# A change to a kernel

A Trainium2 kernel in raw Bass. Each change is traced through the code before it is run; then its result is given, and at the end why.

## The inputs

The reference program's inputs, by name, type and shape:

~~~text
L0_attn_x: float32 [2, 1024, 128]
L0_attn_W_q: float32 [128, 128]
L0_attn_W_k: float32 [128, 128]
L0_attn_W_v: float32 [128, 128]
L0_attn_W_o: float32 [128, 128]
L0_ffn_ln_gamma: float32 [128]
L0_ffn_ln_beta: float32 [128]
L0_ffn_fc1_q: int32 [128, 512]
L0_ffn_fc1_scales: float32 [1, 512]
L0_ffn_fc1_bias: float32 [512]
L0_ffn_fc2_q: int32 [512, 128]
L0_ffn_fc2_scales: float32 [4, 128]
L0_ffn_fc2_bias: float32 [128]
L1_attn_ln_gamma: float32 [128]
L1_attn_ln_beta: float32 [128]
L1_attn_Wq: float32 [128, 128]
L1_attn_bq: float32 [128]
L1_attn_Wk: float32 [128, 128]
L1_attn_bk: float32 [128]
L1_attn_Wv: float32 [128, 128]
L1_attn_bv: float32 [128]
L1_attn_Wo: float32 [128, 128]
L1_attn_bo: float32 [128]
L1_attn_mu: float32 [1, 1, 1, 1]
L1_ffn_w_gate: int32 [384, 128]
L1_ffn_w_up: int32 [384, 128]
L1_ffn_w_down: int32 [128, 384]
L2_attn_norm1_g: float32 [128]
L2_attn_norm1_b: float32 [128]
L2_attn_qkv_w: float32 [384, 128]
L2_attn_proj_w: float32 [128, 128]
L2_attn_proj_b: float32 [128]
L2_attn_norm2_g: float32 [128]
L2_attn_norm2_b: float32 [128]
L2_attn_fc1_w: float32 [512, 128]
L2_attn_fc1_b: float32 [512]
L2_attn_fc2_w: float32 [128, 512]
L2_attn_fc2_b: float32 [128]
L2_ffn_gate_w: float32 [16, 128]
L2_ffn_gate_bias: float32 [16]
L2_ffn_gate_proj: float32 [16, 176, 128]
L2_ffn_up_proj: float32 [16, 176, 128]
L2_ffn_down_proj: float32 [16, 128, 176]
L2_ffn_shared_gate_w: float32 [352, 128]
L2_ffn_shared_up_w: float32 [352, 128]
L2_ffn_shared_down_w: float32 [128, 352]
L3_attn_Wq: float32 [128, 128]
L3_attn_bq: float32 [128]
L3_attn_Wk: float32 [128, 128]
L3_attn_bk: float32 [128]
L3_attn_Wv: float32 [128, 128]
L3_attn_bv: float32 [128]
L3_attn_Wo: float32 [128, 128]
L3_attn_bo: float32 [128]
L3_ffn_Wr: float32 [128, 8]
L3_ffn_br: float32 [8]
L3_ffn_W1: float32 [8, 128, 512]
L3_ffn_b1: float32 [8, 512]
L3_ffn_W2: float32 [8, 512, 128]
L3_ffn_b2: float32 [8, 128]
~~~

## The kernel

This version passes the check below. Parts that the changes do not touch are left out, as marked.

~~~python
import concourse.bass as bass
from concourse import mybir
from contextlib import ExitStack
F32 = mybir.dt.float32
BF16 = mybir.dt.bfloat16
F32R = mybir.dt.float32r
I32 = mybir.dt.int32
ALU = mybir.AluOpType
ACT = mybir.ActivationFunctionType
AX = mybir.AxisListType
P = 128
D = 128
B = 2
S = 1024
# ... lines 15 to 17 left out
NC = TOK // CH
# ... lines 19 to 24 left out
QH = S // CH
# ... lines 26 to 42 left out
E3, F3 = 8, 512
# ... lines 44 to 51 left out
def sandwich(nc, x, w, cols, rows, rope, fc1q, fc2q, s2row, l1int, l2fc, r2w, r2b, moe2,
             r3b, moe3a, moe3b, consts, out):
    ctx = ExitStack()
    with ctx:
# ... lines 56 to 62 left out
        with nc.sbuf_tensor("SHARED", [P, NARENA + TOK], F32) as shared:
# ... lines 64 to 244 left out
        def dve_edge(dve, own, e, before=lambda c: None):
# ... lines 246 to 326 left out
        A = {}
# ... lines 328 to 1138 left out
        def pe_ffn_down(pe, n, w2, hid, bias, c):
            pe.wait_ge(A[n, "f_act"], 4 * c + 4)
            for i in range(TPC):
                pe_y(pe, TPC * c + i, [(hid[c % 2][:, m, i * P:i * P + P], w2[:, m * D:m * D + D])
# ... lines 1143 to 2036 left out
                else:
                    dve.wait_ge(A[5, "sg"], i + 1)
                    gate = SG5[i % 2]
                dve.wait_ge(A[5, "um"], i + 1)
                dve.tensor_tensor(up_bank5(i), gate, up_bank5(i), ALU.mult).then_inc(A[5, "p"], 1)
                c1, r1 = divmod(i + 1, R2)
                if i + 1 < N5 and r1 >= SHARED5 and not gate_on_pool5(c1, r1):
                    gate5(dve, i + 1)
                dve_beside_moe5(dve, own, c, r)
            rest(N5 - 1)
        def dve_beside_moe5(dve, own, c, r):
            if c == 0 and r == 0:
                dve_x(dve, own, edges[5], 2)
            if c == 0 and r == 1:
                dve_x(dve, own, edges[5], 3)
            if c == 0 and r == 12:
                dve_route5_a(dve, own, 1)
            if c == 0 and r == 15:
                dve_route5_b(dve, own, 1)
            if c == 0 and r == 18:
                dve_route5_c(dve, own, 1)
            if c == 0 and r == 21:
                dve_route5_d(dve, own, 1)
            if c and r == (12 if c == 3 else 5):
                dve_y(dve, own, edges[6], c - 1)
            if c and r == (14 if c == 3 else 6):
                dve_x(dve, own, edges[6], c - 1)
            if c in (1, 2) and r == 15:
                dve_lin_features(dve, c - 1, 0)
            if c in (1, 2) and r == 18:
                dve_lin_features(dve, c - 1, 1)
            if c == 2 and r == 20:
                dve_lin_kv(dve, 0)
            if c == 3 and r == 0:
                dve_y(dve, own, edges[7], 0)
            if c == 3 and r == 1:
                dve_y(dve, own, edges[7], 1)
            if c == 3 and r == 2:
                dve_x(dve, own, edges[7], 0)
            if c == 3 and r == 3:
                dve_x(dve, own, edges[7], 1)
            if c == 3 and r == 10:
                dve_logits7(dve, 0)
                dve_logits7(dve, 1)
            if c == 3 and r == 11:
                dve_route7_a(dve, own, 0)
            if c == 3 and r == 13:
                dve_route7_b(dve, own, 0)
            if c == 3 and r == 15:
                dve_route7_b2(dve, own, 0)
            if c == 3 and r == 17:
                dve_route7_c(dve, own, 0)
        def pool_moe5(pool, pw):
            for i in range(N5):
                c, r = divmod(i, R2)
                if gate_on_pool5(c, r):
                    if not gate_on_pool5(c, r - 1) and i > SHARED5:
                        pool.wait_ge(A[5, "t"], weighted(i))
                    gate5(pool, i)
                pool_beside_moe5(pw, c, r)
        def pool_beside_moe5(pw, c, r):
            if c and r == (13 if c == 3 else 6):
                pool_y(pw, edges[6], c - 1)
            if c and r == (15 if c == 3 else 7):
                pool_x(pw, edges[6], c - 1)
            if c == 3 and r in (1, 2):
                pool_y(pw, edges[7], r - 1)
            if c == 3 and r in (3, 4):
                pool_x(pw, edges[7], r - 3)
        def pool_from_moe5(pool, pw):
            pool.wait_ge(late_in[3], 16 * N_LATE[3])
            pool_split7(pool, 0)
            pool_rest_of_h(pool, 7, 0)
            pool_rest_of_h(pool, 7, 1)
            pool_split7(pool, 1)
            pool_y(pw, edges[6], 3)
            pool_x(pw, edges[6], 3)
            pool.wait_ge(late_in[4], 16 * N_LATE[4])
            pool_split7(pool, 2)
            pool_split7(pool, 3)
# ... lines 2117 to 2139 stand in the diff
            k = slice(e * F3, e * F3 + F3)
            pool_split_weights(pool, 7, W7[0, e], M3A[:, k], M3AH[:, k], M3AL[:, k])
        def pool_split7_down(pool, e):
            k = slice(e * F3, e * F3 + F3)
# ... lines 2144 to 2150 stand in the diff
        LAG7 = 4
        RING7 = LAG7 + 1
        HM7 = (0, 1, 2, 5)
        GE7 = [spare[:, 512 * i:512 * i + 512] for i in range(4)] + [arena(2560, 512)]
        HG7 = [rounded(512 * i, 512) for i in range(RING7)]
        HL7 = [work_rounded(512 * i, 512) for i in (0, 1, 2, 3, 9)]
        YE7 = [work(2048 + 512 * i, 512) for i in range(2)]
        CA7 = work(3072, 512)
        CB7 = work(3584, 512)
        CC7 = work(4096, 512)
        ACC7 = arena(11776, TOK)
        M7 = E3 * 4
        N7 = M7 * NC
        def grid7(i, e):
            at = S + D + i * KT * E3
            return QSF[:, at:at + KT * e].rearrange("p (t e) -> p t e", e=e)
        SC7, SEL7, U7, V7, W7_, BEST7, MX7 = [grid7(i, E3) for i in range(6)] + [grid7(6, 2)]
        def pe_logits7(pe, c):
            pe.wait_ge(h_ready, edges[7].n_x(c))
            for t in tiles(c):
                at = t % TPC * E3
                ins = pe.matmul(bank(6 + c % QH, at, at + E3), tile(XH, t), R3W, start=True, stop=True)
            ins.then_inc(A[7, "lg"], 1)
        def dve_logits7(dve, c):
            dve.wait_ge(A[7, "lg"], c + 1)
            k = slice(c % QH * TPC, c % QH * TPC + TPC)
            dve.tensor_tensor(SC7[:, k], bank(6 + c % QH, 0, TPC * E3).rearrange("p (t e) -> p t e", e=E3),
                              R3B.unsqueeze(1).broadcast_to([P, TPC, E3]), ALU.add).then_inc(A[7, "lgs"], 1)
        def dve_route7_a(dve, own, b):
            dve.wait_ge(A[7, "lgs"], QH * b + QH)
            own.link(dve.tensor_reduce(out=MX7[:, :, 0:1], in_=SC7, axis=AX.X, op=ALU.max))
            dve.tensor_tensor(SC7, SC7, MX7[:, :, 0:1].broadcast_to([P, KT, E3]), ALU.subtract)\
               .then_inc(A[7, "sc"], 1)
        def dve_route7_b(dve, own, b):
            dve.wait_ge(A[7, "sc2"], 2 * b + 1)
            own.link(dve.tensor_reduce(out=MX7[:, :, 0:1], in_=SC7, axis=AX.X, op=ALU.add))
            own.link(dve.reciprocal(MX7[:, :, 1:2], MX7[:, :, 0:1]))
            own.link(dve.tensor_tensor(SC7, SC7, MX7[:, :, 1:2].broadcast_to([P, KT, E3]), ALU.mult))
            dve_top_k(dve, own, SC7, E3, 2, SEL7, BEST7, (U7, V7, W7_), KT)
        def dve_route7_b2(dve, own, b):
            dve_top_k_ties(dve, own, SC7, E3, 2, SEL7, BEST7, (U7, V7, W7_), KT)
            dve.tensor_tensor(SC7, SC7, BEST7[:, :, 0:1].broadcast_to([P, KT, E3]), ALU.subtract)\
               .then_inc(A[7, "sc"], 1)
        def dve_route7_c(dve, own, b):
            dve.wait_ge(A[7, "sc2"], 2 * b + 2)
            own.link(dve.tensor_tensor(SEL7, SEL7, SC7, ALU.mult))
            own.link(dve.tensor_reduce(out=MX7[:, :, 0:1], in_=SEL7, axis=AX.X, op=ALU.add))
            own.link(dve.reciprocal(MX7[:, :, 1:2], MX7[:, :, 0:1]))
            for h in range(QH):
                k = slice(h * TPC, h * TPC + TPC)
                ins = dve.tensor_tensor(CW7[b][:, :, h], SEL7[:, k], MX7[:, k, 1:2].broadcast_to([P, TPC, E3]), ALU.mult)
            ins.then_inc(A[7, "cw"], 1)
        def act_route7(act, b, i):
            flat = SC7.rearrange("p t e -> p (t e)")
            act.wait_ge(A[7, "sc"], 2 * b + i + 1)
            act.activation(flat, flat, ACT.Exp).then_inc(A[7, "sc2"], 1)
        def pe_turn_weights7(pe, b):
            pe.wait_ge(A[7, "cw"], b + 1)
            for k in range(TPC):
                ins = pe.transpose(bank(6, k * P, k * P + P)[0:QH * E3], CW7[b][:, k].rearrange("p h e -> p (h e)"),
                                   ident[:, :])
            ins.then_inc(A[7, "cwT"], 1)
        def act_turn_weights7(act, b):
            act.wait_ge(A[7, "cwT"], b + 1)
            if b:
                act.wait_ge(A[5, "wx"], 16 * (B + b))
            act.activation(WT7, bank(6)[0:QH * E3], ACT.Copy).then_inc(A[7, "cwTs"], 1)
        def sp_weights_out7(sp, b):
            sp.wait_ge(A[7, "cwTs"], b + 1)
            sp.dma_start(wx7[QH * E3 * b:QH * E3 * (b + 1)], WT7).then_inc(A[5, "wx"], 16)
            sp.wait_ge(A[5, "wx"], 16 * (B + b + 1))
        def sp_weights7(sp, n):
            slot = n % len(WB7)
            if n >= len(WB7):
                sp.wait_ge(A[7, "cc"], n - len(WB7) + 1)
            sp.dma_start(WB7[slot], wx7[n:n + 1].broadcast_to([P, CH])).then_inc(w5_in[SEM7[slot]], 16)
        def weights_landed7(n):
            slot = n % len(WB7)
            stage5 = [len(owners(j)) for k in range(NC) for j in range(SHARED5, R2)][SEM7[slot]::len(WB5)]
            return w5_in[SEM7[slot]], 16 * (sum(stage5) + n // len(WB7) + 1)
        def summed(n):
            c, e = divmod(n, E3)
            return (E3 - 1) * c + e
        def pe_moe7(pe):
            pe.wait_ge(A[7, "cwTs"], 1)
            pe_turn_y(pe, edges[6], 3, OT5, A[5, "ot"], NC)
            def second(i):
                n, k = divmod(i, 4)
                m = i % M7
                e = n % E3
                if k == 0 and n >= 2:
                    pe.wait_ge(A[7, "ye"], n - 1)
                at = slice(m * D, m * D + D)
                if raw7(i):
                    pe.wait_ge(A[7, "ge"], i + 1)
                    pe.matmul(bank(3 + n % 2), M3B[:, at], GE7[i % RING7], start=k == 0, stop=k == 3)\
# ... lines 2247 to 2253 stand in the diff
            for i in range(N7 + LAG7):
                c, m = divmod(i, M7)
                if i < N7:
                    if m == 0:
                        pe.wait_ge(A[7, "htl"], c + 1)
                    if c == 0 and m % 4 == 0:
                        pe.wait_ge(A[7, "w"], W7[0, m // 4] + 1)
                    if i >= len(HM7):
                        pe.wait_ge(A[7, "ge"], i - len(HM7) + 1)
                    at = slice(m * P, m * P + P)
                    pe_parts(pe, bank(HM7[i % len(HM7)]), (M3AH[:, at], M3AL[:, at]), (chunk(hR, c), chunk(HTL[7], c)),
                             True, True).then_inc(A[7, "hm"], 1)
                if LAG7 <= i < N7 + LAG7:
                    second(i - LAG7)
                pe_beside_moe7(pe, c, m)
            pe_turn_y(pe, edges["end"], 3, ACC7, A[7, "acc"], summed(E3 * NC - 1))
        def pe_beside_moe7(pe, c, m):
            if c == 0 and m == 4:
                pe_lin_features(pe, 2, 0)
            if c == 0 and m == 9:
                pe_lin_features(pe, 2, 1)
            if c == 0 and m == 11:
                pe.wait_ge(A[6, "vf"], 5)
                pe_turn_x(pe, edges[6], 3)
            if c == 0 and m == 14:
                pe_lin_features(pe, 3, 0)
            if c == 0 and m == 18:
                pe_lin_features(pe, 3, 1)
            if c == 0 and m == 23:
                pe_lin_kv(pe, 1)
            if c == 0 and m == 26:
                pe_lin_out(pe, 1)
            if c == 0 and m == 31:
                pe_lin_proj(pe, 1)
            if c == 1 and m == 11:
                pe_turn_x(pe, edges[7], 2)
            if c == 1 and m == 12:
                pe_turn_x(pe, edges[7], 3)
            if c == 1 and m == 16:
                pe_logits7(pe, 2)
                pe_logits7(pe, 3)
            if c == 1 and m == 30:
                pe_turn_weights7(pe, 1)
            if c == 2 and m == 14:
                pe.wait_ge(A[7, "cwTs"], 2)
                pe_turn_y(pe, edges["end"], 0, ACC7, A[7, "acc"], summed(E3 - 1))
            if c == 2 and m == 18:
                pe_turn_y(pe, edges["end"], 1, ACC7, A[7, "acc"], summed(2 * E3 - 1))
            if c == 3 and m == 14:
                pe.wait_ge(x_sum, edges["end"].n_y(0))
                pe_turn_y(pe, edges["end"], 2, ACC7, A[7, "acc"], summed(3 * E3 - 1))
        def act_moe7(act):
            for i in range(N7 + 5):
                c, m = divmod(i, M7)
                if i < N7:
                    act.wait_ge(A[7, "hm"], i + 1)
                    if i >= RING7:
                        if raw7(i - RING7):
                            act.wait_ge(A[7, "w2"], i - RING7 + 1)
                        else:
                            act.wait_ge(A[7, "lo"], hidden_split7(i - RING7))
                    act.activation(GE7[i % RING7], bank(HM7[i % len(HM7)]), ACT.Gelu, bias=col("eb1", m)).then_inc(A[7, "ge"], 1)
                if 1 <= i < N7 + 1 and not raw7(i - 1):
                    n = i - 1
                    act.wait_ge(A[7, "ge"], n + 1)
                    if n >= RING7:
                        act.wait_ge(A[7, "w2"], n - RING7 + 1)
                    act.activation(HG7[n % RING7], GE7[n % RING7], ACT.Copy).then_inc(A[7, "hi"], 1)
                if i % 4 == 0 and 8 <= i:
                    n = (i - 8) // 4
                    act.wait_ge(A[7, "w2"], 4 * n + 4)
                    if n >= 2:
                        act.wait_ge(A[7, "cb"], n - 1)
                    act.activation(YE7[n % 2], bank(3 + n % 2), ACT.Identity, bias=col("eb2", n % E3))\
                       .then_inc(A[7, "ye"], 1)
                act_beside_moe7(act, c, m)
        def act_beside_moe7(act, c, m):
            if c == 0 and m == 5:
                act_lin_features(act, 2, 0)
            if c == 0 and m == 10:
# ... lines 2334 to 2352 left out
        def dve_moe7(dve, own):
# ... lines 2354 to 2378 left out
            for i in range(N7 + 9):
                c, m = divmod(i, M7)
                if i < N7 and not raw7(i):
                    dve.wait_ge(A[7, "hi"], hidden_split7(i))
                    if i >= RING7:
                        dve.wait_ge(A[7, "w2"], i - RING7 + 1)
# ... lines 2385 to 2808 left out
~~~

## The check

Each version is built for the chip and then run in the instruction-level simulator with its race detector on. The run must end, and the outputs must be finite and agree with the reference within bounds. A version can fail by a data race, a semaphore race, a deadlock, NaN or inf, wrong values, a read of memory that it has not written, or a refusal by the build. The simulator fills memory that was never written with NaN and refuses most reads of bytes that still belong to an earlier tile.

## Change 1, to the kernel above

~~~diff
--- before.py
+++ after.py
@@ -2117,23 +2117,29 @@
             pool.wait_ge(late_in[5], 16 * N_LATE[5])
             for e in range(4, E3):
                 pool_split7(pool, e)
+            for e in range(E3):
+                if FIRST7[e] == 1:
+                    pool_split7_down(pool, e)
             for c in range(2, 4):
                 pool_y(pw, edges[7], c)
             for c in range(2, 4):
                 pool_x(pw, edges[7], c)
             for c in range(2, 4):
                 pool_rest_of_h(pool, 7, c)
-            for e in RAW7:
-                pool.wait_ge(A[7, "w2"], M7 + 4 * e + 4)
-                pool_split7_down(pool, e)
+            for e in range(E3):
+                if FIRST7[e] == 2:
+                    pool.wait_ge(A[7, "w2"], M7 + 4 * e + 4)
+                    pool_split7_down(pool, e)
             for c in range(NC):
                 pool_y(pw, edges["end"], c)
-        RAW7 = (1, 2, 4, 5)
-        SPLITS7 = [(n, e) for e in range(E3) for n in range(2) if n == 0 or e not in RAW7] + [(1, e) for e in RAW7]
+        RAW7 = ((1, 2, 4), (3, 4, 6), (), ())
+        FIRST7 = [min(c for c in range(NC) if e not in RAW7[c]) for e in range(E3)]
+        SPLITS7 = [(n, e) for e in range(E3) for n in range(2) if n == 0 or FIRST7[e] == 0]\
+            + [(1, e) for c in range(1, NC) for e in range(E3) if FIRST7[e] == c]
         W7 = {piece: i for i, piece in enumerate(SPLITS7)}
         def raw7(i):
             c, m = divmod(i, M7)
-            return c < QH and m // 4 in RAW7
+            return m // 4 in RAW7[c]
         def hidden_split7(i):
             return sum(not raw7(j) for j in range(i + 1))
         def pool_split7_up(pool, e):
@@ -2144,7 +2150,7 @@
             pool_split_weights(pool, 7, W7[1, e], M3B[:, k], M3BH[:, k], M3BL[:, k])
         def pool_split7(pool, e):
             pool_split7_up(pool, e)
-            if e not in RAW7:
+            if FIRST7[e] == 0:
                 pool_split7_down(pool, e)
         for nm in ("hm", "ge", "hi", "lo", "w2", "ye", "ca", "cb", "cc", "acc", "lgs"):
             A[7, nm] = sem(f"S7_{nm}")
@@ -2247,7 +2253,7 @@
                       .then_inc(A[7, "w2"], 1)
                     return
                 pe.wait_ge(A[7, "hi"], hidden_split7(i))
-                if k == 0 and n // E3 == (QH if e in RAW7 else 0):
+                if k == 0 and n // E3 == FIRST7[e]:
                     pe.wait_ge(A[7, "w"], W7[1, e] + 1)
                 pe_hidden_parts(pe, bank(3 + n % 2), (M3BH[:, at], M3BL[:, at]), (HG7[i % RING7], HL7[i % RING7]),
                                 k == 0, k == 3, A[7, "lo"], hidden_split7(i)).then_inc(A[7, "w2"], 1)
~~~

### Trace

1. The diff, hunk by hunk.
- Hunk 1, Pool tail: the wait-free downs for FIRST7 == 1 now come before the edge-7 work of chunks 2 and 3. The guarded downs shrink to FIRST7 == 2. It touches M3B, M3BH, M3BL and semaphores `w` and `w2`.
- Hunk 1, tables: RAW7 becomes one tuple per chunk, FIRST7 is new, and SPLITS7, W7 and raw7 follow.
- Hunk 2: `pool_split7` takes the down half when FIRST7[e] == 0.
- Hunk 3: the PE waits for W7[1, e] in chunk FIRST7[e].

2. Tables by hand. The code indexes QH chunks per batch with B = 2, and RAW7 has four entries, so NC = 4, QH = 2, M7 = 32, N7 = 128. FIRST7: e0 = 0, e1 = 1 (raw in chunk 0, not in chunk 1), e2 = 1, e3 = 0, e4 = 2 (raw in 0 and 1), e5 = e6 = e7 = 0. The `min` never sees an empty sequence, since RAW7[2] is empty. `FIRST7` is used in `pool_from_moe5` above its assignment, but as a closure read when the function is called, as `RAW7` was.

3. Does the Pool issue order match W7? SPLITS7 is (0,0),(1,0),(0,1),(0,2),(0,3),(1,3),(0,4),(0,5),(1,5),(0,6),(1,6),(0,7),(1,7), then (1,1),(1,2), then (1,4): 16 pieces. Pool runs split7(0), split7(1) (up only), 2 (up only), 3 (both), 4 (up only), 5, 6, 7 (both), then down(1), down(2), and after the edges down(4). The orders agree piece by piece, so W7[1,1] = 13, W7[1,2] = 14, W7[1,4] = 15.

4. Does each split read of the PE wait for its piece? For e = 0, 3, 5, 6, 7 the wait falls at chunk 0; for e = 1 it is `w` >= 14 at n = 9; for e = 2, 15 at n = 10; for e = 4, 16 at n = 20. In each case this is the first non-raw n of that expert: `n // E3 == FIRST7[e]` and raw7 false meet there. Later non-raw chunks of the same expert follow on the same PE queue. The up halves keep `W7[0, m // 4] + 1` in chunk 0, with the renumbered values.

5. Deadlock over `w` and `w2`? Down(1) and down(2) have no printed wait, so nothing of chunk 0 or 1 holds them apart from the Pool work before them. PE at n = 9 needs `w` = 14, which Pool reaches before `pool_y(pw, edges[7], 2)`. PE turns edge 7 chunks 2 and 3 at c = 1, m = 11 and 12. By then second(i) has reached i = 39 or 40, having needed 14 and 15 pieces, all earlier in Pool order. The remaining `w2` wait is 32 + 16 + 4 = 52, all of whose matmuls precede n = 20. They need no (1,4) piece, because e = 4 is raw in chunks 0 and 1. The cycle does not form.

6. Rings across raw and split trips. GE7 has five slots. First trips: i = 5 reuses slot 0; i - 5 = 0 is split, so ACT waits `lo` >= 1. At i = 9, i - 5 = 4 is raw, so it waits `w2` >= 5. Middle trip, chunk 1: i = 49 reuses the slot of 44, where e = 3 is raw, so `w2` >= 45; PE issues second(44) at its trip 48, before hm 50, so ACT is not ahead of what it waits for. At i = 57, i - 5 = 52 is e = 5, split, and waits `lo` = hidden_split7(52). Up to i = 31, split trips number 20 (five experts), then 32..43 add 12, and 52 is the first of e = 5: 33. ACT increments `hi` in the same sequence, since both use the one function. At the end i = 127: slot 2, i - 5 = 122, split, chunk 3. HG7 writes wait for `w2` of n - 5 whether that one was raw or split.

7. Index range: RAW7[c] with c = 4 would fail where the old `c < QH` gave False. ACT calls raw7(i - RING7) with i < N7, and raw7(i - 1) under `i < N7 + 1`, so at most 127. The printed DVE use sits behind `i < N7 and`. PE's second runs to 127. The remaining DVE lines are left out.

8. PSUM: bank 3 + n % 2 takes one expert group of four k. raw7 depends on n alone within the four, since m // 4 is constant, so a group never mixes raw and split matmuls. `start=k == 0` opens it in both branches. By the Trainium skill's PSUM page, the first matmul's flag clears the bits of the whole bank on the quadrants it writes; only one group is open per bank here. The `ye` wait for reuse after two groups is unchanged.

9. The removed wait: the old loop held each raw expert's down split behind `M7 + 4 * e + 4`, its last raw read. Down(1) now has no wait for the chunk-0 raw reads `M3B[:, at]` at i = 4..7, nor down(2) for i = 8..11. Does the split write M3B? The call is `pool_split_weights(pool, 7, W7[1, e], M3B[:, k], M3BH[:, k], M3BL[:, k])`: one input name and two other names for outputs. If the outputs are other bytes, Pool and PE both only read M3B, and these SBUF reads by PE and Pool need no order. If M3BL or M3BH overlaid M3B, it would be a race here. The definitions are left out.

10. The second view of the same question: e = 3 and e = 6 are split in chunk 0 and read raw in chunk 1 (n = 11 and 14). An overlay would also give wrong operands there. This schedule can only work with M3B intact after the split. Nothing printed shows a write to M3B after its load. On the other side, the exact old count is what a write-after-read guard would look like, which keeps some doubt.

11. Are the M3B bytes present for the new raw reads? For e = 3 and 6 in chunk 1, Pool read M3B of those experts in split7 after late_in[4] and late_in[5], and PE waited for those pieces at chunk 0. For e = 1, 2, 4 the raw reads in chunk 0 are as they were. M3BH and M3BL of e = 1, 2, 4 are written before the PE waits in step 4.

12. Operands: M3B with GE7 in the raw branch and the H/L pairs in the other are existing forms; Pool's split touches SBUF names only, never PSUM. Values: the raw product uses the unsplit operands, so a moved raw chunk loses no precision on the printed lines.

13. Weighing: counts, piece order, rings and progress all close. The riskiest access is Pool's unguarded down split of experts 1 and 2 beside PE's raw reads; the call with separate outputs M3BH and M3BL closes it on the printed lines. Should those names overlay M3B, a data race would be met first, with wrong values for experts 3 and 6 behind it. The forecast is a pass, with that doubt left.

Verdict before the run: it passes the check (chance of passing: 60 in 100).

### Result

The version failed with a data race.

~~~text
RaceCondition: Single-core race (core 0)
WRITE(ROUNDED14784) without proper synchronization with prior op READ(SHARED) which is PE instruction #5968, but this WRITE is only synchronized with PE instructions through #5924.
Prior Instruction I-9546 :  PE Matmult wait:S[S7_ge]>=5 out=[dt.float32@PS_set+2048:[[4096, 128], [1, 512]]] in=[dt.float32@SHARED_set+2560:[[34816, 128], [1, 512]], dt.float32@SHARED_set+19392:[[34816, 128], [1, 128]]] start_tensor_calc=True stop_tensor_calc=False tile_size=(128, 128) tile_position=(0, 0)  update:S[S7_w2]++1
Current Instruction I-1510 :  PL TensorTensor wait:S[S7_w_own]>=14 out=[dt.float32r@ROUNDED14784_set+4608:[[8768, 128], [1, 512]]] in=[dt.float32@SHARED_set+19392:[[34816, 128], [1, 512]], dt.float32@ROUNDED3584_set+4608:[[11200, 128], [1, 512]]] op=AluOpType.subtract  update:S[S7_w]++1
~~~

## Trying a fix

Steps 9 and 10 raise this hazard, but step 13 dismisses it. ROUNDED14784 plus 4608 equals 19392, the SHARED column that PE reads and the subtract itself takes as input, so M3BL lies over M3B. `S7_ge>=5` names i = 4, the first raw matmul of expert 1. The added FIRST7 == 1 loop runs Pool's `pool_split7_down` with no wait for that read; expert 2 has the same slip. The same overlay spoils experts 3 and 6: `RAW7[1]` reads them raw in chunk 1 after their split in chunk 0. The repair tried below waits for the last raw read of experts 1 and 2, `w2` >= 4 * e + 4, and keeps every expert split once it has been split. Guarding the early loop keeps its new place, and trimming `RAW7[1]` to expert 4 leaves FIRST7 unchanged.

~~~diff
--- before.py
+++ after.py
@@ -2120,4 +2120,5 @@
             for e in range(E3):
                 if FIRST7[e] == 1:
+                    pool.wait_ge(A[7, "w2"], 4 * e + 4)
                     pool_split7_down(pool, e)
             for c in range(2, 4):
@@ -2133,5 +2134,5 @@
             for c in range(NC):
                 pool_y(pw, edges["end"], c)
-        RAW7 = ((1, 2, 4), (3, 4, 6), (), ())
+        RAW7 = ((1, 2, 4), (4,), (), ())
         FIRST7 = [min(c for c in range(NC) if e not in RAW7[c]) for e in range(E3)]
         SPLITS7 = [(n, e) for e in range(E3) for n in range(2) if n == 0 or FIRST7[e] == 0]\
~~~

The guards are 8 for expert 1 and 12 for expert 2; PE reaches the latter at trip 15, before any use of their down pieces or of edge 7 chunks 2 and 3. Expert 4 keeps its guard of 52. FIRST7 and the piece order stay, and the ring counts follow raw7. The remaining risks are a left-out Pool dependency inside the first trips and another tenant of the M3BH bytes; both look small, so a pass is likely. Chance of passing: 86 in 100.

The patched version passed the check.

The run confirms that the two edits together let the check pass; neither was run alone, and the patched version was not run on a chip. The patch cures the fault. Its guards give up part of the overlap of Pool's early splits with chunk 0, and experts 3 and 6 lose their raw trips in chunk 1. Adding 3 and 6 to `RAW7[0]` would keep those trips; that was not tried.

## Why change 1 failed

A write in place must be ordered after the last read of the old bytes, and no later read may expect them. Before the change, `M7 + 4 * e + 4` in Pool's tail gave that order, and one RAW7 for both early chunks kept a split expert split. A run on a chip would be at risk too: the skill's overview page calls unsynchronised access by independent engines to the same memory a real hazard.

The trace in hindsight. Step 9 named the exact pair and left it open on a condition: "If the outputs are other bytes, Pool and PE both only read M3B". Step 13 then closed it by the parameter names, so distinct names were taken for distinct bytes. The old wait `pool.wait_ge(A[7, "w2"], M7 + 4 * e + 4)`, dropped for experts 1 and 2, argued against that. For expert 1 it asked for 40, the count just after its last raw matmul, while experts never raw had no such wait. The new H and L of a raw expert had no earlier reader in the printed PE code, so a write over M3B was its natural purpose.

Step 10 saw that this count looks like a write-after-read guard and kept some doubt; step 13 gave it too little weight. Step 11 was wrong to hold M3B present for experts 3 and 6 in chunk 1, and to call the chunk-0 raw reads of experts 1 and 2 as they were, since those had lost their guard. Step 12 was wrong to say the raw product uses unsplit operands. The counts in steps 2 to 6 hold for the failing version. In the patched version the order of the pieces, with 13, 14 and 15 for the moved ones, is unchanged, while the split counts of chunk 1 are not.

To carry over. When a change drops a wait that stood at the exact count of the last read of a buffer, treat the next call as a write over that buffer until its output addresses show otherwise. Then check that no later trip reads the raw form after that call.
